# A change to a kernel

A Trainium2 kernel in Tile for eight cores. Each change is traced through the code before it is run; then its result is given, and at the end why.

## The inputs

From the reference program:

~~~python
kernel_name = 'mk_adaln_d1_jaxref_r8_dc744c'
~~~

The reference program's inputs, by name, type and shape, before any split over the cores:

~~~text
L0_attn_x: bfloat16 [16, 512, 128]
L0_attn_W_DKV: bfloat16 [128, 32]
L0_attn_W_UK: bfloat16 [32, 128]
L0_attn_W_UV: bfloat16 [32, 128]
L0_attn_W_UQ: bfloat16 [128, 128]
L0_attn_W_O: bfloat16 [128, 128]
L0_ffn_wqkv: bfloat16 [2, 128, 1536]
L0_ffn_q_scale: bfloat16 [2, 64]
L0_ffn_k_scale: bfloat16 [2, 64]
L0_ffn_wo: bfloat16 [2, 512, 128]
L0_ffn_ln_g: bfloat16 [2, 128]
L0_ffn_ln_b: bfloat16 [2, 128]
L0_ffn_w1: bfloat16 [2, 128, 682]
L0_ffn_b1: bfloat16 [2, 682]
L0_ffn_w2: bfloat16 [2, 341, 128]
L0_ffn_b2: bfloat16 [2, 128]
L0_c: bfloat16 [16, 128]
L0_wmod: bfloat16 [128, 768]
~~~

## The kernel

This version passes the check below. Parts that the changes do not touch are left out, as marked.

~~~python
import numpy as np
import ml_dtypes
from concourse import mybir
BF = mybir.dt.bfloat16
F32 = mybir.dt.float32
F16 = mybir.dt.float16
AF = mybir.ActivationFunctionType
ALU = mybir.AluOpType
MESH = ("core_a", "core_b", "hbm")
T = 512
HID = 341
CH = [(0, 128), (128, 128), (256, 85)]
def input_shard_spec():
    return {"L0_attn_x": (MESH, None, None), "L0_c": (MESH, None)}
def _tables():
    half = np.arange(0, 64, 2, dtype=np.float64)
    inv = 1.0 / 10000.0 ** (half / 64)
    t = np.arange(T, dtype=np.float64)
    fr = t[:, None] * inv[None, :]
    base = (half + 0.4 * 64) / (1.4 * 64)
    power = (t - T // 2) / 32.0
    sc = base[None, :] ** power[:, None]
    cos, sin = np.cos(fr), np.sin(fr)
    out = np.stack([np.tile(m.T, (4, 1)) for m in (cos * sc, sin * sc, cos / sc, sin / sc)], 1)
    return out.astype(np.float32).astype(ml_dtypes.bfloat16)
def _consts():
    eye = np.eye(128)
    cen = eye - 1.0 / 128
    mean = np.full((128, 128), 1.0 / 128)
    ones = np.ones((128, 128))
# ... lines 31 to 36 left out
    ind = np.zeros((128, 32))
    rep = np.zeros((128, 128))
    lom = np.zeros((128, 1))
# ... lines 40 to 46 left out
    am = np.zeros((64, 128))
    bm = np.zeros((64, 64))
    am[0, 0:63] = 1
    am0 = np.zeros((64, 128))
# ... lines 51 to 57 left out
    neg = np.concatenate([am, am0, bm], 1)
    neg = np.concatenate([neg, neg], 0)
    c = np.concatenate([eye, cen, mean, ones, headmask, onesz, ind, rep, neg, lom], 1)
    return c.astype(np.float32).astype(ml_dtypes.bfloat16)
def kernel(tc, ins, outs):
# ... lines 63 to 70 left out
    PS = bass.MemoryType.PSUM
    V = nc.vector
    A = nc.scalar
    G = nc.gpsimd
    PE = nc.tensor
    ctx = []
    def pool(**kw):
        p = tc.tile_pool(**kw)
        ctx.append(p)
        return p.__enter__()
    cp = pool(name="cp", bufs=1)
    wk = pool(name="wk", bufs=1)
    nc.scalar.preload_act_table_set("natural_log_exp_and_others")
    con = cp.tile([128, con_np.shape[1]], BF, name="con")
    xr = [cp.tile([128, 4, 128], BF, name=f"xr{b}") for b in range(2)]
    crow = cp.tile([2, 128], BF, name="crow")
    w_uq = cp.tile([128, 128], BF, name="w_uq")
    w_dkv4 = cp.tile([128, 4, 32], BF, name="w_dkv4")
    w_uk = cp.tile([32, 128], BF, name="w_uk")
    w_uv = cp.tile([32, 128], BF, name="w_uv")
    w_o = cp.tile([128, 128], BF, name="w_o")
    wmod = wk.tile([128, 4, T], BF, tag="u1", name="u", bufs=2)[:].rearrange("p i t -> p (i t)")[:, 0:768]
    tab = wk.tile([128, 4, T], BF, tag="bs1", name="bs", bufs=1)
    wraw = wk.tile([128, 4, T], BF, tag="a0", name="a", bufs=2)[:].rearrange("p (l n) t -> p l (n t)", l=2)
    wv = cp.tile([128, 2, 512], BF, name="wv")
    wo = cp.tile([128, 2, 4, 128], BF, name="wo")
    w1 = wk.tile([128, 4, T], BF, tag="a1", name="a", bufs=2)[:].rearrange("p i t -> p (i t)")[:, 0:1364].rearrange("p (l n) -> p l n", l=2)
    w2 = cp.tile([128, 2, 3, 128], BF, name="w2")
    vrow = cp.tile([26, 128], BF, name="vrow")
# ... lines 100 to 122 left out
    Vz = [cp.tile([128, 4, 16, 32], F16, name=f"Vz{b}") for b in range(2)]
# ... lines 124 to 127 left out
        qs, ks = ins["L0_ffn_q_scale"], ins["L0_ffn_k_scale"]
# ... lines 129 to 142 left out
    eye = con[:, 0:128]
    cen = con[:, 128:256]
    mean = con[:, 256:384]
    ones = con[:, 384:512]
    hmask = con[:, 512:528]
    onesz = con[:, 528:656]
    ind = con[:, 656:688]
    rep = con[:, 688:816]
    am = con[:, 816:944]
    am0 = con[:, 944:1072]
    eps = cp.tile([128, 2], F32, name="eps")
    V.memset(eps[:, 0:1], 1e-5)
    V.memset(eps[:, 1:2], 15.0 * float(np.log(2.0)))
    pa = tc.tile_pool(name="pa", bufs=6, space=PS)
    pac = tc.tile_pool(name="pac", bufs=1, space=PS)
    mpool = pa.__enter__()
    acc = pac.__enter__()
    cur = {0: (mpool, "m"), 1: (mpool, "m")}
    def ps(b, shape=(128, 512), dt=F32):
        p, tag = cur[b]
        return p.tile(list(shape), dt, tag=tag, name="m")
    def w(b, tag, shape, dt, bufs=1):
        return wk.tile(list(shape), dt, tag=f"{tag}{b}", name=tag, bufs=bufs)
    def ln(b, srcs, dst, gamma=None, beta=None):
        xc = ps(b)
        for n, src in enumerate(srcs):
            PE.matmul(xc[:, :], lhsT=cen, rhs=src, start=n == 0, stop=n == len(srcs) - 1)
        sq = w(b, "lnsq", [128, T], BF)
        A.activation(sq[:], xc[:, :], AF.Square)
        yield
        vr = ps(b)
        PE.matmul(vr[:, :], lhsT=mean, rhs=sq[:], start=True, stop=True)
        rs = w(b, "lnr", [128, T], F32)
# ... lines 176 to 184 left out
    xT = [cp.tile([128, T], BF, name=f"xT{b}") for b in range(2)]
    def xpose(b):
        p = ps(b, [128, 4, 128], BF)
        for c in range(4):
            PE.transpose(p[:, c, :], xr[b][:, c, :], eye)
        V.tensor_copy(out=xT[b][:].rearrange("f (p c) -> f p c", c=4), in_=p[:].rearrange("f c p -> f p c"))
    mod = cp.tile([128, 6, 2], F32, name="mod")
    gg = cp.tile([128, 2, 2], F32, name="gg")
    def modulation():
        vp = ps(0, [128, 2], BF)
        PE.transpose(vp[:, :], crow[:, :], con[0:2, 0:2])
        cc = cp.tile([128, 2], F32, name="cc")
        V.tensor_copy(out=cc[:], in_=vp[:, :])
        e1 = cp.tile([128, 2], F32, name="e1")
        A.activation(e1[:], cc[:], AF.Exp, scale=-1.0)
        V.tensor_scalar(out=e1[:], in0=e1[:], scalar1=1.0, scalar2=None, op0=ALU.add)
        V.reciprocal(e1[:], e1[:])
        sf = cp.tile([128, 2], F32, name="sf")
        V.tensor_tensor(out=sf[:], in0=e1[:], in1=cc[:], op=ALU.mult)
        sc = cp.tile([128, 3, 2], BF, name="sc")
        V.tensor_copy(out=sc[:, 0, :], in_=sf[:])
        V.tensor_tensor(out=sf[:], in0=sf[:], in1=sc[:, 0, :], op=ALU.subtract)
        V.tensor_copy(out=sc[:, 1, :], in_=sf[:])
        V.tensor_tensor(out=sf[:], in0=sf[:], in1=sc[:, 1, :], op=ALU.subtract)
        V.tensor_copy(out=sc[:, 2, :], in_=sf[:])
# ... lines 210 to 213 left out
        V.tensor_copy(out=mod[:], in_=mp[:, :, :])
        V.tensor_scalar(out=mod[:, 1:5:3, :], in0=mod[:, 1:5:3, :], scalar1=1.0, scalar2=None, op0=ALU.add)
    def gates():
        g1 = cp.tile([128, 2, 2], F32, name="g1")
        gr = mod[:, 2:6:3, :]
        V.tensor_scalar(out=g1[:], in0=gr, scalar1=0.0, scalar2=2.0, op0=ALU.is_ge, op1=ALU.mult)
        V.tensor_scalar(out=g1[:], in0=g1[:], scalar1=-1.0, scalar2=None, op0=ALU.add)
        V.tensor_tensor(out=gg[:], in0=gr, in1=g1[:], op=ALU.mult)
        V.tensor_scalar(out=gg[:], in0=gg[:], scalar1=0.25, scalar2=None, op0=ALU.max)
        V.tensor_tensor(out=gg[:], in0=gg[:], in1=g1[:], op=ALU.mult)
    wt = cp.tile([128, 512], F16, name="wt")
    def fold():
        V.tensor_copy(out=w_dkv4[:, 1:4, :], in_=w_dkv4[:, 0:1, :].broadcast_to([128, 3, 32]))
        tp = ps(0, [128, 128], BF)
        PE.transpose(tp[:, :], w_uq[:], eye)
        uqT = cp.tile([128, 128], BF, name="uqT")
        V.tensor_copy(out=uqT[:], in_=tp[:, :])
        tp = ps(0, [128, 32], BF)
        PE.transpose(tp[:, :], w_uk[:], con[0:32, 0:32])
        ukT = cp.tile([128, 32], BF, name="ukT")
        V.tensor_copy(out=ukT[:], in_=tp[:, :])
        ukx = cp.tile([128, 16, 32], BF, name="ukx")
        V.tensor_tensor(out=ukx[:], in0=ukT[:].unsqueeze(1).broadcast_to([128, 16, 32]),
                        in1=hmask.unsqueeze(2).broadcast_to([128, 16, 32]), op=ALU.mult)
        wtp = ps(0)
        PE.matmul(wtp[:, :], lhsT=uqT[:], rhs=ukx[:].rearrange("p h l -> p (h l)"), start=True, stop=True)
        V.tensor_copy(out=wt[:], in_=wtp[:, :])
    SC1 = 1.0 / float(np.sqrt(8.0))
    DS = 2.0 ** -30
    guard = {"on": False, "m": None, "ml": None}
    rmax = [cp.tile([128, T], F32, name=f"rmax{b}") for b in range(2)]
    pz = [cp.tile([128, T], BF, name=f"pz{b}") for b in range(2)]
    mine = [cp.tile([128, T + 16 * b], BF, name=f"mine{b}") for b in range(2)]
    c4s, qts, accs = [None, None], [None, None], [None, None]
    xs2 = [cp.tile([128, T], BF, name=f"x2{b}") for b in range(2)]
    xf = [cp.tile([128, T], F32, name=f"xf{b}") for b in range(2)]
    def prep(b):
        h = w(b, "hm", [128, 3, T], F16)[:, 0, :]
        yield from ln(b, [xT[b][:]], h[:], mod[:, 1, b:b + 1], mod[:, 0, b:b + 1])
        c4 = w(b, "xh", [128, T], F16)
        p = ps(b)
        PE.matmul(p[:, :], lhsT=w_dkv4[:].rearrange("p j l -> p (j l)"), rhs=h[:], start=True, stop=True)
        V.tensor_copy(out=c4[:], in_=p[:, :])
        yield
        qt = w(b, "oT", [128, 4, T], F16)
        for g in range(4):
            p = ps(b)
            PE.matmul(p[:, :], lhsT=wt[:, 128 * g:128 * g + 128], rhs=h[:], start=True, stop=True)
            if b == 0 and g % 2:
                A.activation(qt[:, g, :], p[:, :], AF.Copy)
            else:
                V.tensor_copy(out=qt[:, g, :], in_=p[:, :])
            yield
        p = ps(b, [128, 4, 128])
        for i in range(4):
            PE.matmul(p[:, i, :], lhsT=c4[0:32, 128 * i:128 * i + 128], rhs=w_uv[:], start=True, stop=True)
        src = p[:].rearrange("p i (g j d) -> p i g j d", g=4, j=4)
        for j in range(4):
            V.tensor_copy(out=Vz[b][:, :, j::4, 8 * j:8 * j + 8], in_=src[:, :, :, j, :])
        c4s[b], qts[b] = c4, qt
        yield
    hd = lambda r, j: (j + r) % 4 * 4 + j
# ... lines 276 to 281 left out
    NU = len(units)
    pts = {}
    def S(b, u):
        c4, qt = c4s[b], qts[b]
        banks = [ps(b) for j in range(4)]
# ... lines 287 to 297 left out
        tiles = []
        for j in range(4):
            pt = wk.tile([128, T], BF, tag="pt", name="pt", bufs=14)
# ... lines 301 to 310 left out
    def PV(b, u):
        if u == 0:
            accs[b] = [ps(1 - b) if guard["on"] else acc.tile([128, T], F32, tag=t, name=t) for t in ("nm", "dn")]
        for which in range(2):
            dst = accs[b][which]
            for m in range(len(units[u][0])):
                for j in range(4):
                    h, i, o = units[u][j][m]
                    g = h // 4
                    W = T - 128 * i
                    lhs = Vz[b][:, i, h, :] if which == 0 else onesz[:, 32 * j:32 * j + 32]
                    PE.matmul(dst[32 * g:32 * g + 32, 128 * i:T], lhsT=lhs, rhs=pts[b, u][j][:, o:o + W],
                              start=u == 0, stop=u == NU - 1, skip_group_check=True, tile_position=(0, 32 * g))
    def tail(b):
        nm, dn = accs[b]
        ld = w(b, "ld", [128, T], F32, bufs=2)
        o1 = w(b, "hm", [128, 3, T], F16)[:, 0, :]
        with tc.high_priority():
            A.activation(ld[:], dn[:, :], AF.Ln, scale=DS)
            A.activation(ld[:], ld[:], AF.Exp, scale=-1.0)
            V.scalar_tensor_tensor(out=o1[:], in0=nm[:, :], scalar=DS, in1=ld[:], op0=ALU.mult, op1=ALU.mult)
        if not guard["on"]:
            G.tensor_copy(out=rmax[b][:], in_=ld[:])
        yield
        yield
        p = ps(b)
        PE.matmul(p[:, :], lhsT=w_o[:], rhs=o1[:], start=True, stop=True)
        V.tensor_scalar(out=xs2[b][:], in0=p[:, :], scalar1=gg[:, 0, b:b + 1], scalar2=None, op0=ALU.mult)
        yield
        yield from ln(b, [xT[b][:], xs2[b][:]], xf[b][:], mod[:, 4, b:b + 1], mod[:, 3, b:b + 1])
    neg = cp.tile([128, T], BF, name="neg")
    vc = cp.tile([128, 26], F32, name="vc")
    tabl = [cp.tile([128, 8, T], BF, name=f"tab{l}") for l in range(2)]
    w1g = cp.tile([128, 2, 682], F16, name="w1g")
    b1c = cp.tile([128, 2, 6], F32, name="b1c")
    lbb = cp.tile([128, 2], BF, name="lbb")
    lom = cp.tile([128, 1], F32, name="lom")
    wqk = cp.tile([128, 2, 2, 512], BF, name="wqk")
    def ffn_consts():
        V.tensor_copy(out=neg[:].rearrange("p (w r) -> p w r", w=8), in_=con[:, 1072:1136].unsqueeze(1).broadcast_to([128, 8, 64]))
        V.tensor_copy(out=lom[:], in_=con[:, 1136:1137])
        vp = ps(0, [128, 26], BF)
        PE.transpose(vp[:, :], vrow[:, :], con[0:26, 0:26])
        V.tensor_copy(out=vc[:], in_=vp[:, :])
        yield
        for l in range(2):
            for n in range(2):
                for g in range(2):
                    o = 512 * n + 256 * g
                    V.tensor_copy(out=wqk[:, l, n, 256 * g:256 * g + 256].rearrange("p (h j d) -> p h j d", h=2, j=4),
                                  in_=wraw[:, l, o:o + 256].rearrange("p (j h d) -> p h j d", j=4, h=2))
            yield
        for l in range(2):
            for n in range(2):
                for h in range(2):
                    c = 4 * n + 2 * h + l
                    V.tensor_scalar(out=tabl[l][:, 4 * n + h, :], in0=tab[:, 2 * n, :], scalar1=vc[:, c:c + 1], scalar2=None, op0=ALU.mult)
                    c = 4 * n + 2 * (1 - h) + l
                    V.tensor_scalar(out=tabl[l][:, 4 * n + 2 + h, :], in0=tab[:, 2 * n + 1, :], scalar1=vc[:, c:c + 1], scalar2=2.0 * h - 1.0, op0=ALU.mult, op1=ALU.mult)
                yield
        V.tensor_copy(out=lbb[:], in_=vc[:, 10:12])
        bp = ps(0, [128, 2, 6])
        V.memset(b1c[:], 0.0)
        for l in range(2):
            V.tensor_scalar(out=w1g[:, l, :], in0=w1[:, l, :], scalar1=vc[:, 8 + l:9 + l], scalar2=None, op0=ALU.mult)
            for g in range(2):
                for k, (o, n) in enumerate(CH):
                    PE.matmul(bp[0:n, l, 3 * g + k:3 * g + k + 1], lhsT=w1[:, l, g * HID + o:g * HID + o + n], rhs=lbb[:, l:l + 1], start=True, stop=True)
            for n0, n1, k0, k1 in ((0, 128, 0, 2), (0, 85, 2, 3)):
                v = lambda t: t[:].rearrange("p l (g k) -> p l g k", g=2)[n0:n1, l, :, k0:k1]
                vv = vc[:, 14:26].rearrange("p (l g k) -> p l g k", l=2, g=2)[n0:n1, l, :, k0:k1]
                V.tensor_tensor(out=v(b1c), in0=v(bp), in1=vv, op=ALU.add)
            yield
    def drive(*gens):
        gens = [g for g in gens]
        while gens:
            for g in list(gens):
                try:
                    next(g)
                except StopIteration:
                    gens.remove(g)
    def seq(*gens):
        for g in gens:
            yield from g
    KP, V1, V2 = [], [], []
    hsT = [cp.tile([128, T], F16, name=f"hs{b}") for b in range(2)]
    for b in range(2):
        G.memset(hsT[b][64:128, 0:1], 0.0)
    for b in range(2):
        V1.append(cp.tile([128, 4, T], F16, name=f"V1{b}"))
        V2.append(Vz[b][:].rearrange("p i h m -> p i (h m)"))
        t = cp.tile([128, 4, 64 + T], BF, name=f"KP{b}")
        for i in range(4):
            G.memset(t[:, i, 0:64], 0.0)
        KP.append(t)
    def shift(src, dst):
        A.activation(dst[0:64, :], src[0:64, :], AF.Copy)
        V.tensor_copy(out=dst[64:128, 1:T], in_=src[64:128, 0:T - 1])
    mode = {"dve": True}
    def evac(dst, src):
        if mode["dve"]:
            V.tensor_copy(out=dst, in_=src)
        else:
            A.activation(dst, src, AF.Copy)
    scr = nc.dram_tensor("row_max", [2, 64, 128], BF, kind="Internal")
    scrl = nc.dram_tensor("row_max_local", [2, 64, 64], BF, kind="Internal")
    def attn_max(b):
        c4, qt = c4s[b], qts[b]
        mx = w(b, "nf", [128, T], F32)[:, 0:64]
        for h in range(16):
            j, g = h % 4, h // 4
            r = slice(32 * j, 32 * j + 32)
            for qi in range(4):
                n = 128 * (qi + 1)
                p = ps(b)
                PE.matmul(p[:, 0:n], lhsT=qt[r, g, 128 * qi:n], rhs=c4[r, 0:n], start=True, stop=True)
                sb = w(b, "lnr", [128, T], F32)
                A.activation(sb[:, 0:n], p[:, 0:n], AF.Copy)
                G.affine_select(out=sb[:, n - 128:n], in_=sb[:, n - 128:n], pattern=[[-1, 128]], compare_op=ALU.is_ge, fill=-1e30, base=0, channel_multiplier=1)
                V.tensor_reduce(out=mx[:, 4 * h + qi:4 * h + qi + 1], in_=sb[:, 0:n], op=ALU.max, axis=mybir.AxisListType.X)
        mb = w(b, "nh", [128, T], BF)[:, 0:64]
        V.tensor_scalar(out=mb, in0=mx, scalar1=-1.0, scalar2=None, op0=ALU.mult)
        tp = ps(b, [64, 128], BF)
        PE.transpose(tp[:, :], mb, eye)
        mt = w(b, "nr", [128, T], BF)[0:64, 0:128]
        V.tensor_copy(out=mt, in_=tp[:, :])
        nc.sync.dma_start(out=scr[b, :, :], in_=mt)
        rows = w(b, "bs", [128, 4, T], BF)
        for j in range(4):
            nc.sync.dma_start(out=rows[32 * j:32 * j + 1, :, :], in_=scr[b, :, :].rearrange("(g j q) f -> j g (q f)", g=4, j=4)[j:j + 1])
        guard["m"] = rows
    def local_max(b, q):
        mx = w(b, "nf", [128, T], F32)[:, 0:64]
        for i in range(4):
            for e in range(2):
                r = slice(64 * e, 64 * e + 64)
                for hf in range(2):
                    p = ps(b)
                    PE.matmul(p[0:64, :], lhsT=neg[r, 0:64], rhs=am[r, :].unsqueeze(1).broadcast_to([64, 4, 128]), start=True, stop=False, skip_group_check=True)
                    if hf == 0:
                        PE.matmul(p[0:64, 0:128], lhsT=neg[r, 0:64], rhs=am0[r, :], start=False, stop=False, skip_group_check=True)
                    rj = slice(64 * e + 32 * (i % 2), 64 * e + 32 * (i % 2) + 32)
                    for k in range(4):
                        v = 4 * hf + k
                        for t in (i // 2 * 2, i // 2 * 2 + 1):
                            PE.matmul(p[0:64, 128 * k:128 * k + 128], lhsT=q[rj, t, 64 * v:64 * v + 64], rhs=KP[b][rj, t, 64 * v:64 * v + 128], start=False, stop=True, skip_group_check=True)
                    c = 8 * (2 * i + e) + 4 * hf
                    V.tensor_reduce(out=mx[0:64, c:c + 4], in_=p[0:64, :].rearrange("p (k f) -> p k f", k=4), op=ALU.max, axis=mybir.AxisListType.X)
        mb = w(b, "nh", [128, T], BF)[:, 0:64]
        V.tensor_scalar(out=mb[0:64, :], in0=mx[0:64, :], scalar1=-1.0, scalar2=None, op0=ALU.mult)
        tp = ps(b, [64, 64], BF)
        PE.transpose(tp[:, :], mb[0:64, :], con[0:64, 0:64])
        mt = w(b, "nr", [128, T], BF)[0:64, 0:128]
        V.tensor_copy(out=mt[:, 0:64], in_=tp[:, :])
        nc.sync.dma_start(out=scrl[b, :, :], in_=mt[:, 0:64])
        rows = w(b, "bs", [128, 4, T], BF)
        for j in range(4):
            nc.sync.dma_start(out=rows[32 * j:32 * j + 1, :, :], in_=scrl[b, :, :].rearrange("(i e v) f -> e i (v f)", i=4, e=2)[j // 2:j // 2 + 1])
        guard["ml"] = rows
    def local(b, l):
        hs = hsT[b]
        shift(xf[b][:], hs[:])
        yield
        if l == 0:
            G.memset(V2[b][0:64, 0, :], 0.0)
        ts = []
        sqs = []
        for n in range(2):
            a = w(b, "a", [128, 4, T], BF, bufs=2)
            bs = w(b, "bs", [128, 4, T], BF)
            for i in range(4):
                sq = w(b, "sq", [128, T], BF, bufs=8)
                sqs.append(sq)
                p = ps(b)
                PE.matmul(p[:, :], lhsT=wqk[:, l, n, 128 * i:128 * i + 128], rhs=hs[:], start=True, stop=True)
                evac(a[:, i, :], p[:, :])
                (V if i >= 2 else G).tensor_tensor(out=sq[:], in0=a[:, i, :], in1=a[:, i, :], op=ALU.mult)
                yield
            u = w(b, "u", [128, 4, T], BF, bufs=2)
            gh = lambda t: t[:].rearrange("p (g h) t -> p g h t", g=2)
            tb = lambda t, h: tabl[l][:, 4 * n + 2 * t + h, :].unsqueeze(1).broadcast_to([128, 2, T])
            for h in range(2):
                V.tensor_tensor(out=gh(u)[:, :, h, :], in0=gh(a)[:, :, h, :], in1=tb(0, h), op=ALU.mult)
                V.tensor_tensor(out=gh(bs)[:, :, h, :], in0=gh(a)[:, :, 1 - h, :], in1=tb(1, h), op=ALU.mult)
            V.tensor_tensor(out=u[:], in0=u[:], in1=bs[:], op=ALU.add)
            ts.append(u)
            yield
        for c in range(4):
            p = ps(b)
            PE.matmul(p[:, :], lhsT=hs[:, 128 * c:128 * c + 128], rhs=wv[:, l, :], start=True, stop=True)
            evac(V1[b][:, c, :], p[:, :])
            yield
        nc.sync.dma_start(out=V2[b][64:128, :, :], in_=V1[b][0:64, :, :])
        nc.sync.dma_start(out=V2[b][0:64, 1:4, :], in_=V1[b][64:128, 0:3, :])
        n2 = ps(b)
        for h in range(2):
            for i in range(4):
                PE.matmul(n2[32 * i:32 * i + 32, :], lhsT=ind, rhs=sqs[2 * i + h][:], start=h == 0, stop=h == 1, tile_position=(0, 32 * i), skip_group_check=True)
        nf = w(b, "nf", [128, T], F32)
        V.tensor_scalar(out=nf[:], in0=n2[:, :], scalar1=1e-24, scalar2=None, op0=ALU.max)
        A.activation(nf[:], nf[:], AF.Ln, scale=float(2.0 ** 30))
        A.activation(nf[:], nf[:], AF.Exp, scale=-0.5, bias=eps[:, 1:2])
        nh = w(b, "nh", [128, T], BF)
        V.tensor_copy(out=nh[:], in_=nf[:])
        nr = w(b, "nr", [128, T], BF)
        V.scalar_tensor_tensor(out=nr[:], in0=nh[:], scalar=lom[:, 0:1], in1=nf[:], op0=ALU.mult, op1=ALU.add)
        yield
        for g in range(2):
            for n in range(2):
                i = 2 * n + g
                p = ps(b)
                PE.matmul(p[:, :], lhsT=rep[32 * i:32 * i + 32, :], rhs=nr[32 * i:32 * i + 32, :], start=True, stop=True)
                dst = ts[0][:, 2 * g:2 * g + 2, :] if n == 0 else KP[b][:, 2 * g:2 * g + 2, 64:64 + T]
                V.tensor_tensor(out=dst, in0=p[:, :].unsqueeze(1).broadcast_to([128, 2, T]), in1=ts[n][:, 2 * g:2 * g + 2, :], op=ALU.mult)
                yield
        if guard["on"]:
            local_max(b, ts[0])
        oT = w(b, "oT", [128, 4, T], F16)
        pts = {}
        def LS(i):
            s = [ps(b) for e in range(2)]
            for lhs, c0, c1 in ((am, 0, T), (am0, 0, 64)):
                for e in range(2):
                    r = slice(64 * e, 64 * e + 64)
                    PE.matmul(s[e][:, c0:c1], lhsT=lhs[r, :], rhs=neg[r, c0:c1], start=c1 == T, stop=False, skip_group_check=True)
            rj = [64 * e + 32 * (i % 2) for e in range(2)]
            for t in (i // 2 * 2, i // 2 * 2 + 1):
                for v in range(8):
                    for e in range(2):
                        PE.matmul(s[e][:, 64 * v:64 * v + 64], lhsT=KP[b][rj[e]:rj[e] + 32, t, 64 * v:64 * v + 128],
                                  rhs=ts[0][rj[e]:rj[e] + 32, t, 64 * v:64 * v + 64], start=False, stop=True, skip_group_check=True)
            if guard["on"]:
                for e in range(2):
                    PE.matmul(s[e][:, :], lhsT=ones[rj[e]:rj[e] + 1, :], rhs=guard["ml"][rj[e]:rj[e] + 1, i, :], start=False, stop=True, skip_group_check=True)
            pts[i] = []
            for e in range(2):
                pt = wk.tile([128, T], BF, tag="pt", name="pt", bufs=14)
                A.activation(pt[:], s[e][:, :], AF.Exp, scale=8.0)
                pts[i].append(pt)
        def LPV(i):
            pt = pts[i]
            nm = ps(b)
            dn = ps(b)
            for e in range(2):
                PE.matmul(dn[64 * e:64 * e + 64, :], lhsT=ones[:, 0:64], rhs=pt[e][:], start=True, stop=True, tile_position=(0, 64 * e))
            for v in range(8):
                vt = V1[b] if v % 2 else V2[b]
                for e in range(2):
                    hd = i // 2 * 4 + 2 * e + i % 2
                    PE.matmul(nm[64 * e:64 * e + 64, 64 * v:64 * v + 64], lhsT=vt[:, v // 2, 64 * hd:64 * hd + 64],
                              rhs=pt[e][:, 64 * v:64 * v + 64], start=True, stop=True, tile_position=(0, 64 * e))
            ld = w(b, "ld", [128, T], F32, bufs=2)
            A.activation(ld[:], dn[:, :], AF.Ln, scale=DS)
            A.activation(ld[:], ld[:], AF.Exp, scale=-1.0)
            V.scalar_tensor_tensor(out=oT[:, i, :], in0=nm[:, :], scalar=DS, in1=ld[:], op0=ALU.mult, op1=ALU.mult)
            if not guard["on"]:
                G.tensor_tensor(out=rmax[b][:], in0=rmax[b][:], in1=ld[:], op=ALU.add)
        LS(0)
        yield
        for i in range(4):
            if i < 3:
                LS(i + 1)
                yield
            LPV(i)
            yield
        p = ps(b)
        for i in range(4):
            PE.matmul(p[:, :], lhsT=wo[:, l, i, :], rhs=oT[:, i, :], start=i == 0, stop=i == 3)
        V.tensor_tensor(out=xf[b][:], in0=p[:, :], in1=xf[b][:], op=ALU.add)
        yield
    def check_sums(b):
        G.tensor_scalar(out=pz[b][:], in0=rmax[b][:], scalar1=2.0 ** 60, scalar2=2.0 ** 100, op0=ALU.is_ge, op1=ALU.mult)
        ck = ps(b, [128, 2, 4])
        for k in range(4):
            for n, src in enumerate((hsT[b], pz[b])):
                PE.matmul(ck[:, 0, k:k + 1], lhsT=src[:, 128 * k:128 * k + 128], rhs=ones[:, 0:1], start=n == 0, stop=n == 1)
        f = cp.tile([128, 4], F32, name=f"ckf{b}")
        V.tensor_scalar(out=f[:], in0=ck[:, 0, :], scalar1=2.0 ** 90, scalar2=None, op0=ALU.is_lt)
        fb = cp.tile([128, 4], BF, name=f"ckb{b}")
        V.scalar_tensor_tensor(out=fb[:], in0=ck[:, 0, :], scalar=-2.0 ** 90, in1=f[:], op0=ALU.is_gt, op1=ALU.mult)
        PE.matmul(ck[:, 1, :], lhsT=ones, rhs=fb[:], start=True, stop=True)
        V.tensor_reduce(out=mine[1][:, T + b:T + b + 1], in_=ck[:, 1, :], op=ALU.min, axis=mybir.AxisListType.X)
    def ffn(b, l):
        hs = hsT[b]
        shift(xf[b][:], hs[:])
        xh = w(b, "xh", [128, T], F16)
        yield from ln(b, [hs[:]], xh[:])
        hm = w(b, "hm", [128, 3, T], F16)
        pg = []
        for k, (o, n) in enumerate(CH):
            pg.append(ps(b))
            PE.matmul(pg[k][0:n, :], lhsT=w1g[:, l, HID + o:HID + o + n], rhs=xh[:], start=True, stop=True)
        def gelu(k):
            n = CH[k][1]
            return A.activation(hm[0:n, k, :], pg[k][0:n, :], AF.Gelu, bias=b1c[0:n, l, 3 + k:4 + k])
        with tc.high_priority():
            first = gelu(0).ins
            with tc.issue_after(first):
                mid = gelu(1).ins
            with tc.issue_after(mid):
                last = gelu(2).ins
            if (b, l) != (1, 1):
                with tc.issue_after(last):
                    nc.scalar.preload_act_table_set("natural_log_exp_and_others")
        yield
        for k, (o, n) in enumerate(CH):
            pa_ = ps(b)
            PE.matmul(pa_[0:n, :], lhsT=w1g[:, l, o:o + n], rhs=xh[:], start=True, stop=True)
            V.scalar_tensor_tensor(out=hm[0:n, k, :], in0=pa_[0:n, :], scalar=b1c[0:n, l, k:k + 1], in1=hm[0:n, k, :], op0=ALU.add, op1=ALU.mult)
        yield
        if l == 1 and not guard["on"]:
            check_sums(b)
        p = ps(b)
        for k, (o, n) in enumerate(CH):
            PE.matmul(p[:, :], lhsT=w2[0:n, l, k, :], rhs=hm[0:n, k, :], start=k == 0, stop=k == 2)
        V.scalar_tensor_tensor(out=xf[b][:], in0=p[:, :], scalar=vc[:, 12 + l:13 + l], in1=xf[b][:], op0=ALU.add, op1=ALU.add)
        yield
    G.memset(mine[1][:, T:], 0.0)
    every = [cp.tile([128, 8, T + 16 * b], BF, name=f"every{b}") for b in range(2)]
    def output(b):
        z = w(b, "nf", [128, T], F32)
        V.scalar_tensor_tensor(out=z[:], in0=xf[b][:], scalar=gg[:, 1, b:b + 1], in1=xT[b][:], op0=ALU.mult, op1=ALU.add)
        zb = w(b, "nh", [128, T], BF)
        V.tensor_tensor(out=zb[:], in0=z[:], in1=xs2[b][:], op=ALU.add)
        p = ps(b, [128, 4, 128], BF)
        for c in range(4):
            PE.transpose(p[:, c, :], zb[:].rearrange("f (p c) -> f c p", c=4)[:, c, :], eye)
        V.tensor_copy(out=mine[b][:, 0:T].rearrange("p (c f) -> p c f", c=4), in_=p[:, :, :])
        with tc.collective(replica_groups=[list(range(8))], shared_outs=[every[b][:]], sems=1) as cc:
            (recv,) = cc.sems
            cc.remote_dma_broadcast_einops(every[b][:], mine[b][:], remote_sem=recv, repeat="R p f -> S p R f")
            cc.wait_inc(recv, 16, acquire=[every[b][:]])
        nc.sync.dma_start(out=out.rearrange("(r b) (p c) f -> b p r (c f)", b=2, c=4)[b], in_=every[b][:, :, 0:T])
        yield
    PEO = {mybir.EngineType.PE}
    def startup():
        modulation()
        yield
        fold()
        yield
        xpose(1)
        gates()
        vdma(nc.sync)
        yield
    def steps(g, n):
        for _ in range(n):
            try:
                next(g)
            except StopIteration:
                return
    def every_n(main, side, n, start=0):
        for k, _ in enumerate(main):
            if k >= start:
                steps(side, n)
    f0 = seq(*(f(0, l) for l in range(2) for f in (local, ffn)), output(0))
    f1 = seq(*(f(1, l) for l in range(2) for f in (local, ffn)), output(1))
    xpose(0)
    drive(prep(0), startup())
    side = seq(prep(1), ffn_consts())
    s0 = seq(tail(0), f0)
    with tc.manual_schedule(engines=PEO):
        for q in range(2 * NU + 2):
            if q < 2 * NU:
                S(*divmod(q, NU))
            if q >= 2:
                PV(*divmod(q - 2, NU))
            if q < NU + 1:
                steps(side, 2)
            else:
                steps(s0, 1 if q < NU + 5 else 2)
        drive(side)
        drive(tail(1))
    pac.__exit__(None, None, None)
    pa.__exit__(None, None, None)
    pb = [tc.tile_pool(name=f"pb{b}", bufs=4, space=PS, reuse_waits="tile") for b in range(2)]
    cur.update({b: (pb[b].__enter__(), f"m{b}") for b in range(2)})
    mode["dve"] = False
    drive(s0, f1)
    okm = cp.tile([128, 1], F32, name="okm")
    V.tensor_reduce(out=okm[:], in_=every[1][:, :, T:T + 2], op=ALU.min, axis=mybir.AxisListType.XY)
    bad = cp.tile([1, 1], mybir.dt.int32, name="bad")
    V.tensor_scalar(out=bad[:], in0=okm[0:1, :], scalar1=127.5, scalar2=None, op0=ALU.is_lt)
    _, (rv,) = nc.values_load_multi_w_load_instructions(bad[0:1, 0:1], min_val=0, max_val=1)
    with tc.If(rv > 0):
        guard["on"] = True
        for b in range(2):
            G.memset(Vz[b][:], 0.0)
            drive(prep(b))
            attn_max(b)
            for u in range(NU):
                S(b, u)
                PV(b, u)
            drive(tail(b))
            for l in range(2):
                drive(local(b, l))
                drive(ffn(b, l))
            drive(output(b))
    for b in (1, 0):
        pb[b].__exit__(None, None, None)
    for p in reversed(ctx):
        p.__exit__(None, None, None)
~~~

## The check

Each version is built for the chip and then run in the instruction-level simulator with its race detector on. The run must end, and the outputs must be finite and agree with the reference within bounds. A version can fail by a data race, a semaphore race, a deadlock, NaN or inf, wrong values, a read of memory that it has not written, or a refusal by the build. The simulator fills memory that was never written with NaN and refuses most reads of bytes that still belong to an earlier tile. Tile gives a tile its slot at its first write; tiles of one tag take their slots in the order in which the code first writes them, while other ready work may be reordered; a deadlock over slots is found when the kernel is built.

## Change 1, to the kernel above

~~~diff
--- before.py
+++ after.py
@@ -467,7 +467,8 @@
         for j in range(4):
             nc.sync.dma_start(out=rows[32 * j:32 * j + 1, :, :], in_=scrl[b, :, :].rearrange("(i e v) f -> e i (v f)", i=4, e=2)[j // 2:j // 2 + 1])
         guard["ml"] = rows
-    def local(b, l):
+    st = [None, None]
+    def local(b, l, first=False):
         hs = hsT[b]
         shift(xf[b][:], hs[:])
         yield
@@ -475,9 +476,12 @@
             G.memset(V2[b][0:64, 0, :], 0.0)
         ts = []
         sqs = []
+        st[b] = {"a": [], "bs": [], "u": ts, "sq": sqs}
         for n in range(2):
             a = w(b, "a", [128, 4, T], BF, bufs=2)
             bs = w(b, "bs", [128, 4, T], BF)
+            st[b]["a"].append(a)
+            st[b]["bs"].append(bs)
             for i in range(4):
                 sq = w(b, "sq", [128, T], BF, bufs=8)
                 sqs.append(sq)
@@ -502,6 +506,8 @@
             yield
         nc.sync.dma_start(out=V2[b][64:128, :, :], in_=V1[b][0:64, :, :])
         nc.sync.dma_start(out=V2[b][0:64, 1:4, :], in_=V1[b][64:128, 0:3, :])
+        if first:
+            return
         n2 = ps(b)
         for h in range(2):
             for i in range(4):
@@ -662,12 +668,10 @@
         for k, _ in enumerate(main):
             if k >= start:
                 steps(side, n)
-    f0 = seq(*(f(0, l) for l in range(2) for f in (local, ffn)), output(0))
-    f1 = seq(*(f(1, l) for l in range(2) for f in (local, ffn)), output(1))
     xpose(0)
     drive(prep(0), startup())
     side = seq(prep(1), ffn_consts())
-    s0 = seq(tail(0), f0)
+    s0 = seq(tail(0), local(0, 0, first=True))
     with tc.manual_schedule(engines=PEO):
         for q in range(2 * NU + 2):
             if q < 2 * NU:
@@ -679,13 +683,322 @@
             else:
                 steps(s0, 1 if q < NU + 5 else 2)
         drive(side)
-        drive(tail(1))
+        drive(s0, tail(1))
     pac.__exit__(None, None, None)
     pa.__exit__(None, None, None)
-    pb = [tc.tile_pool(name=f"pb{b}", bufs=4, space=PS, reuse_waits="tile") for b in range(2)]
-    cur.update({b: (pb[b].__enter__(), f"m{b}") for b in range(2)})
     mode["dve"] = False
-    drive(s0, f1)
+    pbk = tc.tile_pool(name="pbk", bufs=7, space=PS, reuse_waits="tile")
+    pbx = tc.tile_pool(name="pbx", bufs=1, space=PS, reuse_waits="tile")
+    bpool = pbk.__enter__()
+    xpool = pbx.__enter__()
+    banks = [bpool.tile([128, T], F32, tag="k", name="k") for _ in range(7)]
+    tasks, order_of, bank_of = [], {}, {}
+    last_w, last_r = {}, {}
+    LAT = 0.17
+    def task(eng, fn, r=(), w_=(), alloc=(), lat=LAT):
+        deps = set()
+        for k in r:
+            if k in last_w:
+                deps.add(last_w[k])
+        for k in w_:
+            if k in last_w:
+                deps.add(last_w[k])
+            deps.update(last_r.get(k, ()))
+        t = len(tasks)
+        deps.discard(t)
+        tasks.append(dict(eng=eng, fn=fn, deps=deps, alloc=tuple(alloc), lat=lat, uses=[k for k in (*r, *w_) if k[0] == "ps"]))
+        for k in r:
+            last_r.setdefault(k, []).append(t)
+        for k in w_:
+            last_w[k] = t
+            last_r[k] = []
+        return t
+    nid = [0]
+    def vb(n=1):
+        nid[0] += n
+        return [("ps", nid[0] - n + i) for i in range(n)]
+    def B(v):
+        return banks[bank_of[v]]
+    def cp_any(dst, src):
+        def f(e):
+            if e == "A":
+                A.activation(dst, src() if callable(src) else src, AF.Copy)
+            else:
+                V.tensor_copy(out=dst, in_=src() if callable(src) else src)
+        return f
+    for b in range(2):
+        if st[b] is None:
+            st[b] = {"a": [w(b, "a", [128, 4, T], BF, bufs=2) for _ in range(2)], "u": [w(b, "u", [128, 4, T], BF, bufs=2) for _ in range(2)],
+                     "bs": [w(b, "bs", [128, 4, T], BF)] * 2, "sq": [w(b, "sq", [128, T], BF, bufs=8) for _ in range(8)]}
+        st[b].update(nf=w(b, "nf", [128, T], F32), nh=w(b, "nh", [128, T], BF), nr=w(b, "nr", [128, T], BF), oT=w(b, "oT", [128, 4, T], F16),
+                     lnsq=w(b, "lnsq", [128, T], BF), lnr=w(b, "lnr", [128, T], F32), xh=w(b, "xh", [128, T], F16), hm=w(b, "hm", [128, 3, T], F16),
+                     ld=[w(b, "ld", [128, T], F32, bufs=2) for _ in range(2)], pt=[wk.tile([128, T], BF, tag="pt", name="pt", bufs=14) for _ in range(6)])
+    MM = 0.38
+    def t_shift(b):
+        task({"A": 0.52, "V": 0.36}, cp_any(hsT[b][0:64, :], xf[b][0:64, :]), [("xf", b)], [("hs0", b)])
+        task({"V": 0.34}, lambda e: V.tensor_copy(out=hsT[b][64:128, 1:T], in_=xf[b][64:128, 0:T - 1]), [("xf", b)], [("hs1", b)])
+    def t_qk(b, l, n, i):
+        a, sq = st[b]["a"][n], st[b]["sq"][4 * n + i]
+        HS = [("hs0", b), ("hs1", b)]
+        (p,) = vb()
+        task({"P": MM}, lambda e: PE.matmul(B(p)[:, :], lhsT=wqk[:, l, n, 128 * i:128 * i + 128], rhs=hsT[b][:], start=True, stop=True), HS, [p], [p])
+        task({"A": 0.48, "V": 0.6}, cp_any(a[:, i, :], lambda: B(p)[:, :]), [p], [("a", b, n, i)])
+        task({"G": 1.1, "V": 0.34}, lambda e: (V if e == "V" else G).tensor_tensor(out=sq[:], in0=a[:, i, :], in1=a[:, i, :], op=ALU.mult),
+             [("a", b, n, i)], [("sq", b, n, i)])
+    def t_rope(b, l, n):
+        a, bs, u = st[b]["a"][n], st[b]["bs"][n], st[b]["u"][n]
+        gh = lambda t: t[:].rearrange("p (g h) t -> p g h t", g=2)
+        tb = lambda t, h: tabl[l][:, 4 * n + 2 * t + h, :].unsqueeze(1).broadcast_to([128, 2, T])
+        for h in range(2):
+            task({"V": 0.6}, lambda e, h=h: V.tensor_tensor(out=gh(u)[:, :, h, :], in0=gh(a)[:, :, h, :], in1=tb(0, h), op=ALU.mult),
+                 [("a", b, n, h), ("a", b, n, 2 + h)], [("u", b, n, 0, h), ("u", b, n, 1, h)])
+            task({"V": 0.6}, lambda e, h=h: V.tensor_tensor(out=gh(bs)[:, :, h, :], in0=gh(a)[:, :, 1 - h, :], in1=tb(1, h), op=ALU.mult),
+                 [("a", b, n, 1 - h), ("a", b, n, 3 - h)], [("bs", b, h)])
+            k = [("u", b, n, 0, h), ("u", b, n, 1, h)]
+            task({"V": 0.6}, lambda e, h=h: V.tensor_tensor(out=gh(u)[:, :, h, :], in0=gh(u)[:, :, h, :], in1=gh(bs)[:, :, h, :], op=ALU.add), [*k, ("bs", b, h)], k)
+    def t_v(b, l):
+        for c in range(4):
+            (p,) = vb()
+            task({"P": MM}, lambda e, c=c, p=p: PE.matmul(B(p)[:, :], lhsT=hsT[b][:, 128 * c:128 * c + 128], rhs=wv[:, l, :], start=True, stop=True),
+                 [("hs0", b), ("hs1", b)], [p], [p])
+            task({"A": 0.48, "V": 0.6}, cp_any(V1[b][:, c, :], lambda p=p: B(p)[:, :]), [p], [("V1", b, c)])
+        v1 = [("V1", b, c) for c in range(4)]
+        task({"S": 0.6}, lambda e: nc.sync.dma_start(out=V2[b][64:128, :, :], in_=V1[b][0:64, :, :]), v1, [("V2a", b)], lat=2.2)
+        task({"S": 0.6}, lambda e: nc.sync.dma_start(out=V2[b][0:64, 1:4, :], in_=V1[b][64:128, 0:3, :]), v1, [("V2b", b)], lat=2.2)
+    def t_norm(b, l):
+        S_ = st[b]
+        nf, nh, nr, sqs, ts = S_["nf"], S_["nh"], S_["nr"], S_["sq"], S_["u"]
+        (n2,) = vb()
+        def f(e):
+            for h in range(2):
+                for i in range(4):
+                    PE.matmul(B(n2)[32 * i:32 * i + 32, :], lhsT=ind, rhs=sqs[2 * i + h][:], start=h == 0, stop=h == 1, tile_position=(0, 32 * i), skip_group_check=True)
+        task({"P": 0.9}, f, [("sq", b, n, i) for n in range(2) for i in range(4)], [n2], [n2])
+        task({"V": 0.6}, lambda e: V.tensor_scalar(out=nf[:], in0=B(n2)[:, :], scalar1=1e-24, scalar2=None, op0=ALU.max), [n2], [("nf", b)])
+        task({"A": 0.52}, lambda e: A.activation(nf[:], nf[:], AF.Ln, scale=float(2.0 ** 30)), [("nf", b)], [("nf", b)])
+        task({"A": 0.62}, lambda e: A.activation(nf[:], nf[:], AF.Exp, scale=-0.5, bias=eps[:, 1:2]), [("nf", b)], [("nf", b)])
+        task({"V": 0.34}, lambda e: V.tensor_copy(out=nh[:], in_=nf[:]), [("nf", b)], [("nh", b)])
+        task({"V": 0.66}, lambda e: V.scalar_tensor_tensor(out=nr[:], in0=nh[:], scalar=lom[:, 0:1], in1=nf[:], op0=ALU.mult, op1=ALU.add),
+             [("nf", b), ("nh", b)], [("nr", b)])
+        for g in range(2):
+            for n in range(2):
+                i = 2 * n + g
+                (p,) = vb()
+                task({"P": 0.3}, lambda e, i=i, p=p: PE.matmul(B(p)[:, :], lhsT=rep[32 * i:32 * i + 32, :], rhs=nr[32 * i:32 * i + 32, :], start=True, stop=True),
+                     [("nr", b)], [p], [p])
+                dst = ts[0][:, 2 * g:2 * g + 2, :] if n == 0 else KP[b][:, 2 * g:2 * g + 2, 64:64 + T]
+                uk = [("u", b, n, g, 0), ("u", b, n, g, 1)]
+                task({"V": 1.13}, lambda e, n=n, g=g, p=p, dst=dst: V.tensor_tensor(out=dst, in0=B(p)[:, :].unsqueeze(1).broadcast_to([128, 2, T]), in1=ts[n][:, 2 * g:2 * g + 2, :], op=ALU.mult),
+                     [p, *uk], uk if n == 0 else [("KP", b, g)])
+    def t_attn(b, l):
+        S_ = st[b]
+        oT, ts = S_["oT"], S_["u"]
+        def LS(i):
+            g = i // 2
+            s_ = vb(2)
+            rj = [64 * e + 32 * (i % 2) for e in range(2)]
+            def f(_):
+                for lhs, c0, c1 in ((am, 0, T), (am0, 0, 64)):
+                    for e in range(2):
+                        r = slice(64 * e, 64 * e + 64)
+                        PE.matmul(B(s_[e])[:, c0:c1], lhsT=lhs[r, :], rhs=neg[r, c0:c1], start=c1 == T, stop=False, skip_group_check=True)
+                for t in (2 * g, 2 * g + 1):
+                    for v in range(8):
+                        for e in range(2):
+                            PE.matmul(B(s_[e])[:, 64 * v:64 * v + 64], lhsT=KP[b][rj[e]:rj[e] + 32, t, 64 * v:64 * v + 128],
+                                      rhs=ts[0][rj[e]:rj[e] + 32, t, 64 * v:64 * v + 64], start=False, stop=True, skip_group_check=True)
+            task({"P": 1.2}, f, [("u", b, 0, g, 0), ("u", b, 0, g, 1), ("KP", b, g)], s_, s_)
+            for e in range(2):
+                k = (2 * i + e) % 6
+                task({"A": 0.48}, lambda _, e=e, k=k: A.activation(S_["pt"][k][:], B(s_[e])[:, :], AF.Exp, scale=8.0), [s_[e]], [("pt", b, k)])
+        def LPV(i):
+            nm, dn = vb(2)
+            ks = [(2 * i + e) % 6 for e in range(2)]
+            ld = S_["ld"][i % 2]
+            def f(_):
+                pt = [S_["pt"][k] for k in ks]
+                for e in range(2):
+                    PE.matmul(B(dn)[64 * e:64 * e + 64, :], lhsT=ones[:, 0:64], rhs=pt[e][:], start=True, stop=True, tile_position=(0, 64 * e))
+                for v in range(8):
+                    vt = V1[b] if v % 2 else V2[b]
+                    for e in range(2):
+                        hd = i // 2 * 4 + 2 * e + i % 2
+                        PE.matmul(B(nm)[64 * e:64 * e + 64, 64 * v:64 * v + 64], lhsT=vt[:, v // 2, 64 * hd:64 * hd + 64],
+                                  rhs=pt[e][:, 64 * v:64 * v + 64], start=True, stop=True, tile_position=(0, 64 * e))
+            task({"P": 1.0}, f, [("pt", b, ks[0]), ("pt", b, ks[1]), ("V2a", b), ("V2b", b)] + [("V1", b, c) for c in range(4)], [nm, dn], [nm, dn])
+            task({"A": 0.48}, lambda _: A.activation(ld[:], B(dn)[:, :], AF.Ln, scale=DS), [dn], [("ld", b, i % 2)])
+            task({"A": 0.52}, lambda _: A.activation(ld[:], ld[:], AF.Exp, scale=-1.0), [("ld", b, i % 2)], [("ld", b, i % 2)])
+            task({"V": 0.6}, lambda _: V.scalar_tensor_tensor(out=oT[:, i, :], in0=B(nm)[:, :], scalar=DS, in1=ld[:], op0=ALU.mult, op1=ALU.mult),
+                 [nm, ("ld", b, i % 2)], [("oT", b, i)])
+            task({"G": 1.2}, lambda _: G.tensor_tensor(out=rmax[b][:], in0=rmax[b][:], in1=ld[:], op=ALU.add), [("ld", b, i % 2), ("rm", b)], [("rm", b)])
+        LS(0)
+        for i in range(4):
+            if i < 3:
+                LS(i + 1)
+            LPV(i)
+        (p,) = vb()
+        def f(e):
+            for i in range(4):
+                PE.matmul(B(p)[:, :], lhsT=wo[:, l, i, :], rhs=oT[:, i, :], start=i == 0, stop=i == 3)
+        task({"P": 4 * MM}, f, [("oT", b, i) for i in range(4)], [p], [p])
+        task({"V": 0.65}, lambda e: V.tensor_tensor(out=xf[b][:], in0=B(p)[:, :], in1=xf[b][:], op=ALU.add), [p, ("xf", b)], [("xf", b)])
+    def t_ffn(b, l):
+        S_ = st[b]
+        hs, sq, rs, xh, hm = hsT[b], S_["lnsq"], S_["lnr"], S_["xh"], S_["hm"]
+        t_shift(b)
+        xc, vr = vb(2)
+        task({"P": MM}, lambda e: PE.matmul(B(xc)[:, :], lhsT=cen, rhs=hs[:], start=True, stop=True), [("hs0", b), ("hs1", b)], [xc], [xc, vr])
+        task({"A": 0.48}, lambda e: A.activation(sq[:], B(xc)[:, :], AF.Square), [xc], [("lnsq", b)])
+        task({"P": MM}, lambda e: PE.matmul(B(vr)[:, :], lhsT=mean, rhs=sq[:], start=True, stop=True), [("lnsq", b)], [vr])
+        task({"A": 0.57}, lambda e: A.activation(rs[:], B(vr)[:, :], AF.Ln, bias=eps[:, 0:1]), [vr], [("lnr", b)])
+        task({"A": 0.52}, lambda e: A.activation(rs[:], rs[:], AF.Exp, scale=-0.5), [("lnr", b)], [("lnr", b)])
+        task({"V": 0.6}, lambda e: V.tensor_tensor(out=xh[:], in0=B(xc)[:, :], in1=rs[:], op=ALU.mult), [xc, ("lnr", b)], [("xh", b)])
+        pg = vb(3)
+        def f(e):
+            for k, (o, n) in enumerate(CH):
+                PE.matmul(B(pg[k])[0:n, :], lhsT=w1g[:, l, HID + o:HID + o + n], rhs=xh[:], start=True, stop=True)
+        task({"P": 3 * MM}, f, [("xh", b)], pg, pg)
+        def fg(e):
+            for k, (o, n) in enumerate(CH):
+                A.activation(hm[0:n, k, :], B(pg[k])[0:n, :], AF.Gelu, bias=b1c[0:n, l, 3 + k:4 + k])
+            if (b, l) != (1, 1):
+                nc.scalar.preload_act_table_set("natural_log_exp_and_others")
+        task({"A": 4.3}, fg, pg, [("hm", b, k) for k in range(3)], lat=-1.1)
+        for k, (o, n) in enumerate(CH):
+            (p,) = vb()
+            task({"P": MM}, lambda e, p=p, o=o, n=n: PE.matmul(B(p)[0:n, :], lhsT=w1g[:, l, o:o + n], rhs=xh[:], start=True, stop=True), [("xh", b)], [p], [p])
+            task({"V": 0.66}, lambda e, p=p, k=k, n=n: V.scalar_tensor_tensor(out=hm[0:n, k, :], in0=B(p)[0:n, :], scalar=b1c[0:n, l, k:k + 1], in1=hm[0:n, k, :], op0=ALU.add, op1=ALU.mult),
+                 [p, ("hm", b, k)], [("hm", b, k)])
+        (p,) = vb()
+        def f2(e):
+            for k, (o, n) in enumerate(CH):
+                PE.matmul(B(p)[:, :], lhsT=w2[0:n, l, k, :], rhs=hm[0:n, k, :], start=k == 0, stop=k == 2)
+        task({"P": 3 * MM}, f2, [("hm", b, k) for k in range(3)], [p], [p])
+        task({"V": 0.66}, lambda e: V.scalar_tensor_tensor(out=xf[b][:], in0=B(p)[:, :], scalar=vc[:, 12 + l:13 + l], in1=xf[b][:], op0=ALU.add, op1=ALU.add), [p, ("xf", b)], [("xf", b)])
+        if l == 1:
+            (c,) = vb()
+            f_ = cp.tile([128, 4], F32, name=f"ckf{b}")
+            fb = cp.tile([128, 4], BF, name=f"ckb{b}")
+            ck = lambda j: B(c)[:, 4 * j:4 * j + 4]
+            task({"G": 0.9}, lambda e: G.tensor_scalar(out=pz[b][:], in0=rmax[b][:], scalar1=2.0 ** 60, scalar2=2.0 ** 100, op0=ALU.is_ge, op1=ALU.mult), [("rm", b)], [("pz", b)])
+            def fc(e):
+                for k in range(4):
+                    for n, src in enumerate((hs, pz[b])):
+                        PE.matmul(ck(0)[:, k:k + 1], lhsT=src[:, 128 * k:128 * k + 128], rhs=ones[:, 0:1], start=n == 0, stop=n == 1)
+            task({"P": 0.9}, fc, [("pz", b), ("hs0", b), ("hs1", b)], [c], [c])
+            def fd(e):
+                V.tensor_scalar(out=f_[:], in0=ck(0), scalar1=2.0 ** 90, scalar2=None, op0=ALU.is_lt)
+                V.scalar_tensor_tensor(out=fb[:], in0=ck(0), scalar=-2.0 ** 90, in1=f_[:], op0=ALU.is_gt, op1=ALU.mult)
+            task({"V": 0.35}, fd, [c], [("fb", b)])
+            (c2,) = vb()
+            task({"P": 0.15}, lambda e: PE.matmul(B(c2)[:, 0:4], lhsT=ones, rhs=fb[:], start=True, stop=True), [("fb", b)], [c2], [c2])
+            task({"V": 0.15}, lambda e: V.tensor_reduce(out=mine[1][:, T + b:T + b + 1], in_=B(c2)[:, 0:4], op=ALU.min, axis=mybir.AxisListType.X), [c2], [("mine", 1, b)])
+    G.memset(V2[1][0:64, 0, :], 0.0)
+    def gather(b):
+        with tc.collective(replica_groups=[list(range(8))], shared_outs=[every[b][:]], sems=1) as cc:
+            (recv,) = cc.sems
+            cc.remote_dma_broadcast_einops(every[b][:], mine[b][:], remote_sem=recv, repeat="R p f -> S p R f")
+            cc.wait_inc(recv, 16, acquire=[every[b][:]])
+        nc.sync.dma_start(out=out.rearrange("(r b) (p c) f -> b p r (c f)", b=2, c=4)[b], in_=every[b][:, :, 0:T])
+    def t_out(b):
+        S_ = st[b]
+        z, zb = S_["nf"], S_["nh"]
+        task({"V": 0.6}, lambda e: V.scalar_tensor_tensor(out=z[:], in0=xf[b][:], scalar=gg[:, 1, b:b + 1], in1=xT[b][:], op0=ALU.mult, op1=ALU.add), [("xf", b)], [("nf", b)])
+        task({"V": 0.6}, lambda e: V.tensor_tensor(out=zb[:], in0=z[:], in1=xs2[b][:], op=ALU.add), [("nf", b)], [("nh", b)])
+        hold = {}
+        def f(e):
+            hold["p"] = p = xpool.tile([128, 4, 128], BF, tag="x", name="x")
+            for c in range(4):
+                PE.transpose(p[:, c, :], zb[:].rearrange("f (p c) -> f c p", c=4)[:, c, :], eye)
+        task({"P": 0.5}, f, [("nh", b)], [("xp", b)])
+        task({"V": 0.6}, lambda e: V.tensor_copy(out=mine[b][:, 0:T].rearrange("p (c f) -> p c f", c=4), in_=hold["p"][:, :, :]), [("xp", b)], [("mine", b, 2)])
+        task({"G": 6.0}, lambda e: gather(b), [("mine", b, 2)] + ([("mine", 1, 0), ("mine", 1, 1), ("gat",)] if b else []), [("gat",)])
+    for l in range(2):
+        for b in range(2):
+            if (b, l) != (0, 0):
+                t_shift(b)
+                for n in range(2):
+                    for i in range(4):
+                        t_qk(b, l, n, i)
+                    t_rope(b, l, n)
+                t_v(b, l)
+            t_norm(b, l)
+            t_attn(b, l)
+            t_ffn(b, l)
+    t_out(0)
+    t_out(1)
+    def place():
+        N = len(tasks)
+        succ = [[] for _ in range(N)]
+        for t, k in enumerate(tasks):
+            for d in k["deps"]:
+                succ[d].append(t)
+        rank = [0.0] * N
+        for t in reversed(range(N)):
+            k = tasks[t]
+            rank[t] = min(k["eng"].values()) + max([k["lat"] + rank[x] for x in succ[t]], default=0.0)
+        left = [len(k["deps"]) for k in tasks]
+        refs = {}
+        for k in tasks:
+            for v in set(k["uses"]):
+                refs[v] = refs.get(v, 0) + 1
+        free = {e: 0.0 for e in "APVGS"}
+        bank_t = {i: 0.0 for i in range(len(banks))}
+        ready_t = [0.0] * N
+        ready = [t for t in range(N) if left[t] == 0]
+        vend = {}
+        seq_ = []
+        while ready:
+            best = None
+            cands = []
+            for t in ready:
+                k = tasks[t]
+                base = ready_t[t]
+                if k["alloc"]:
+                    if len(bank_t) < len(k["alloc"]):
+                        continue
+                    base = max(base, sorted(bank_t.values())[len(k["alloc"]) - 1])
+                e = min(k["eng"], key=lambda x: max(base, free[x]) + k["eng"][x])
+                cands.append((max(base, free[e]), t, e))
+            m = min(cands)
+            cs = [c for c in cands if c[2] == m[2] and c[0] <= m[0] + 0.06]
+            start, t, e = max(cs, key=lambda c: (rank[c[1]], -c[1]))
+            k = tasks[t]
+            for v in k["alloc"]:
+                i = min(bank_t, key=lambda x: bank_t[x])
+                del bank_t[i]
+                bank_of[v] = i
+            end = start + k["eng"][e]
+            gap = start - free[e]
+            free[e] = end
+            for v in set(k["uses"]):
+                refs[v] -= 1
+                vend[v] = max(vend.get(v, 0.0), end)
+                if refs[v] == 0:
+                    bank_t[bank_of[v]] = vend[v] + LAT
+            ready.remove(t)
+            for x in succ[t]:
+                left[x] -= 1
+                ready_t[x] = max(ready_t[x], end + k["lat"])
+                if left[x] == 0:
+                    ready.append(x)
+            seq_.append((start, len(seq_), t, e, gap))
+        assert len(seq_) == N
+        return seq_
+    plan = place()
+    ET = mybir.EngineType
+    with tc.manual_schedule(engines={ET.PE, ET.Activation, ET.DVE, ET.Pool}):
+        for _, _, t, e, gap in plan:
+            k = tasks[t]
+            if e == "P" and k["alloc"] and gap > 0.3:
+                for _ in range(min(0, int(gap / 0.3))):
+                    PE.matmul(B(k["alloc"][0])[:, :], lhsT=ones, rhs=con[:, 0:512], start=True, stop=True)
+            k["fn"](e)
+    pbx.__exit__(None, None, None)
+    pbk.__exit__(None, None, None)
+    pbf = tc.tile_pool(name="pbf", bufs=8, space=PS, reuse_waits="tile")
+    cur.update({b: (pbf.__enter__() if b == 0 else cur[0][0], "mf") for b in range(1)})
+    cur[1] = cur[0]
     okm = cp.tile([128, 1], F32, name="okm")
     V.tensor_reduce(out=okm[:], in_=every[1][:, :, T:T + 2], op=ALU.min, axis=mybir.AxisListType.XY)
     bad = cp.tile([1, 1], mybir.dt.int32, name="bad")
@@ -705,7 +1018,6 @@
                 drive(local(b, l))
                 drive(ffn(b, l))
             drive(output(b))
-    for b in (1, 0):
-        pb[b].__exit__(None, None, None)
+    pbf.__exit__(None, None, None)
     for p in reversed(ctx):
         p.__exit__(None, None, None)
~~~

### Trace

1. The hunks, in order.
   - `local` gains `first`. It records its tiles in `st[0]`: `a` (tag a0, bufs=2), `bs` (tag bs0, default bufs=1), `u` (u0, bufs=2) and `sq` (sq0, bufs=8).
   - With `first` set, `local` returns after the two V2 DMAs.
   - `f0` and `f1` go. `s0` becomes `seq(tail(0), local(0, 0, first=True))`, drained by `drive(s0, tail(1))`.
   - The pools `pb0` and `pb1` go. `pbk` (7 PSUM slots, seven tiles in `banks`) and `pbx` (1 slot) replace them.
   - A task list with `r`/`w_`/`alloc` keys, a Python placer and an emission loop follow, under manual schedule for PE, Activation, DVE and Pool.
   - Tiles for the rest of the local attention and FFN are created once and kept in `st`.
   - `pbf` (8 slots) serves the guarded branch, and the exits are adapted.

2. PSUM space. `pac` and `pa` are closed before `pbk` and `pbx` open. 7 + 1 tiles of one 2 KiB bank each give 8 banks, which the PSUM page of the Trainium skill states as the total. `pbx` carries tag `x`, with two tiles one after the other: `t_out(0)` then `t_out(1)`. The first is last read by the V copy into `mine[0]`, and nothing there waits on the second. `pbf` opens after both have closed. The space fits.

3. Could two virtual banks live in one physical tile at once? `place` deletes a bank from `bank_t` on `alloc` and returns it only at `refs[v] == 0`, after the last user has been placed. In `t_ffn`, the first task takes `[xc, vr]` together although it writes only `xc`, and `vr` is written later by its own P task. Emission follows `seq_` order, so each reader of a bank is traced before the next writer, and dependencies come from traced accesses on the tile. The line `bank_t[bank_of[v]] = vend[v] + LAT` closes this.

4. Are the task keys complete? In `t_rope`, the bs multiply for h reads `("a", b, n, 1 - h)` and `("a", b, n, 3 - h)`, which matches `gh(a)[:, :, 1 - h, :]`. It writes `("bs", b, h)`, one key for both n, so n=1 waits on the reader of n=0. In `t_attn`, `("pt", b, k)` has k = (2i+e) % 6: LS(0) takes 0,1, LS(1) 2,3, LS(2) 4,5, and LS(3) takes 0,1 again after LPV(0) has been registered as a reader. For the V2 DMAs at l=1, `last_r` holds the l=0 LPV tasks. These keys only choose the emission order, and they keep it valid.

5. Who writes what the first (0,0) tasks read? `t_norm(0, 0)` reads `sqs` from `st[0]["sq"]`, eight tiles written by `local(0, 0, first=True)`, and `ts` from `st[0]["u"]`, two tiles written there. `V1[0]` and `V2[0]` are filled before the `return`. The zero block `V2[1][0:64, 0, :]`, formerly set inside `local(1, 0)`, is now set by `G.memset(V2[1][0:64, 0, :], 0.0)`, traced after `PV(1, ·)`. `xf[0]` comes from `tail(0)`. All of these are present.

6. Next, slots of the kept tiles. The old code made a fresh tile at each use, so each one's life ended within one `local` or `ffn`. The new code keeps handles over both layers. By tag:
   - a0: two tiles and bufs=2, both written at l=0 and again at l=1. Two slots suffice once `wraw` is done.
   - u0: two tiles and bufs=2.
   - sq0: eight tiles and bufs=8.
   - pt: 6 + 6 = 12 tiles against 14 slots, once the earlier ones have been read.
   - ld: two tiles and bufs=2, after `tail`.
   - nf, nh, nr, oT, lnsq, lnr, xh, hm: one kept tile each, with bufs=1.
   - bs1: `[w(b, "bs", [128, 4, T], BF)] * 2` is one tile named twice. It fits one slot after `tab` has been read in `ffn_consts`.

7. That leaves bs0, which does not go through the `* 2` line. `st[0]` is already set, so `if st[b] is None` skips it. For b=0 the list comes from `local`: inside `for n in range(2)` runs `bs = w(b, "bs", [128, 4, T], BF)` and then `st[b]["bs"].append(bs)`. With `bufs=1` as the default of `w`, trip n=0 makes tile X and trip n=1 makes tile Y, both under tag bs0 with one slot. Does X end before Y is first written?

8. Accesses of X run by hand. At l=0, n=0, V writes `gh(bs)[:, :, h, :]` for h = 0, 1, then reads it in `u[:] + bs[:]`. At l=0, n=1, the same happens on Y, so Y's first write needs the only slot. Later, for (b, l) = (0, 1), the loop `if (b, l) != (0, 0)` calls `t_rope(0, 1, 0)`, which takes `bs = st[b]["bs"][n]` with n=0, and that is X. Two V multiplies write X again and two V adds read it. Then `t_rope(0, 1, 1)` takes Y. So X's last accessor comes long after Y's first write.

9. When does X give up its slot? A tile's release depends on all of its accessors, and the whole trace is known when scheduling happens at the exit of the context. X's release therefore comes after the adds of `t_rope(0, 1, 0)`. Y's first write, at l=0, n=1, waits for that release.

10. Does that wait close on itself? Backwards from the add of `t_rope(0, 1, 0)`: it reads `u[0]`, made from `a[0]` of l=1, which is evacuated from a matmul on `hsT[0]`. That is shifted from `xf[0]`, written by the last step of `t_ffn(0, 0)`. That step follows `t_attn(0, 0)`, whose scores read `KP[0]`, written from `ts[1]`, which is `u[1]` of l=0. That `u[1]` is finished by `V.tensor_tensor(out=u[:], in0=u[:], in1=bs[:], op=ALU.add)` with bs = Y. So Y's first write waits on X's release, and X's release waits on data made from Y. No reordering opens the ring, since every link is a data dependence or the single slot.

11. Could bs0 hold more than one slot? The tag is `f"{tag}{b}"`, and all calls for "bs" give no `bufs`. The pool `wk` has bufs=1 as well, and `tab` sits under bs1, not bs0. The guarded `rows` tiles come under bs0 later still and also use one slot. So there is one slot for X and Y.

12. Remaining places, briefly. `cp_any` on Activation or V reads PSUM and writes SBUF, and both engines may do so. The G tasks other than `gather` read `a`, `ld` and `rmax` in SBUF only, consistent with GpSimd having no PSUM access. `min(0, int(gap / 0.3))` gives zero filler matmuls. `lambda _: ...` inside `LPV` captures `i` as that function's own argument. `check_sums` is not reached in the unguarded path, and its replacement writes `mine[1][:, T + b:T + b + 1]` before `gather(1)` through the `("mine", 1, b)` keys. None of these fails earlier.

13. Weighing. The one fault found is the pair of bs0 tiles in a single slot, with the first used again in layer 1. It is certain on every schedule and is met while the kernel is being built, before any value is computed. The left-out parts of `_consts` and `vdma` do not touch tag bs0 in any printed line. The forecast is a slot deadlock found at build.

Verdict before the run: it deadlocks (chance of passing: 6 in 100).

### Result

The version deadlocked.

~~~text
concourse.bass_interp.DeadlockException: Deadlock detected!
Tile bs_1138 (needed by I-1193, InstTensorTensor from kernel.py::498) is waiting for a slot of tag 'bs0' of pool 'wk' (bufs=1); all of that tag's slots are held by bs_1010.
If the tiles on a line above must be live at the same time, raise bufs= for their tag or give some of them another tag.
Core 0, ins I-1196, InstTensorTensor from kernel.py::499 deadlocked waiting for instruction I-1193, InstTensorTensor from kernel.py::498 to complete in instruction I-1196
Core 0, ins I-1196, InstTensorTensor from kernel.py::499 deadlocked waiting for instruction I-1195, InstTensorTensor from kernel.py::498 to complete in instruction I-1196
Core 0, ins I-1353, InstTensorTensor from kernel.py::791 deadlocked waiting for instruction I-1196, InstTensorTensor from kernel.py::499 to complete in instruction I-1353
Core 0, ins I-1363, InstTensorTensor from kernel.py::753 deadlocked waiting for instruction I-1353, InstTensorTensor from kernel.py::791 to start in instruction I-1363
Core 0, ins I-1364, InstTensorTensor from kernel.py::755 deadlocked waiting for instruction I-1363, InstTensorTensor from kernel.py::753 to start in instruction I-1364
Core 0, ins I-1369, InstMatmult from kernel.py::808 deadlocked waiting for instruction I-1353, InstTensorTensor from kernel.py::791 to complete in instruction I-1369
Core 0, ins I-1370, InstMatmult from kernel.py::808 deadlocked waiting for instruction I-1353, InstTensorTensor from kernel.py::791 to complete in instruction I-1370
Core 0, ins I-1370, InstMatmult from kernel.py::808 deadlocked waiting for instruction I-1369, InstMatmult from kernel.py::808 to start in instruction I-1370
Core 0, ins I-1371, InstMatmult from kernels/kernel.p
~~~

## Trying a fix

Steps 7 to 10 found it: bs_1010 is X, the holder of 'bs0', and bs_1138 is Y, whose first write I-1193 waits. The repair must leave X unused after layer 0; `t_rope` already orders both halves through one key, so keeping only Y suffices.

~~~diff
--- before.py
+++ after.py
@@ -482,5 +482,5 @@
             bs = w(b, "bs", [128, 4, T], BF)
             st[b]["a"].append(a)
-            st[b]["bs"].append(bs)
+            st[b]["bs"] = [bs] * 2
             for i in range(4):
                 sq = w(b, "sq", [128, T], BF, bufs=8)
~~~

X now ends at the layer 0 add of n=0, so Y can take the slot and serves both halves of layer 1, as batch 1 already does. The key `("bs", b, h)` makes n=1 wait for the n=0 add. Tag bs0 stays at one slot and no space is added. What remains is a fault hidden behind the build: the gathers under manual Pool order, a reused bank, or the wider pool in the guarded branch. Chance of passing: 80 in 100.

The patched version passed the check.

The run confirms that keeping only the second tile removes the slot cycle, and that nothing hidden behind the build fails the check; the patched version was not run on a chip. The patch cures the fault. It keeps the whole change and gives up no overlap, since tag `bs0` has one slot anyway. Indexing `t_rope` with the last element of `st[b]["bs"]` would serve as well. The text before the run says that the repair must leave X unused after layer 0, which is too strict: as the message says, more `bufs` for the tag or a tag of its own for one tile would also break the ring, if SBUF has the room.

## Why change 1 failed

A tile holds its slot until its last access in the whole trace, so of two tiles that share one slot, the first must not be used again by work that depends on the second. That `bs0` has one slot is shown by the code, where `w` defaults to `bufs=1`, and by the message, which also names the holder. In the passing kernel each call of `local` made fresh tiles, and the `n=0` one was last read by its own `u[:] + bs[:]`.

On a chip. The build stops while the instructions are being ordered, so no program exists and nothing reaches a chip.

The trace in hindsight. The forecast was right, and by the real cause. Steps 7 to 10 decided it, and the message confirms the tag, `bufs=1` and the holder.

Step 12 is too wide in one clause: `cp_any` does not always read PSUM, since `t_shift` passes it `xf[b][0:64, :]` in SBUF, which both engines may read as well, so nothing in the forecast changes. The ring was not followed through every listed instruction, but the printed part agrees with step 10.

The open doubts of steps 2, 3, 4 and 12 about banks, keys and engines are settled for the simulator only, by the patched version, which passed with those lines as printed. Steps 11 and 13 assumed nothing unseen uses tag `bs0`.

To carry over. When a change keeps handles to tiles that were made afresh on each pass, count for each tag how many tiles are live at once, each from its first write to its last access, and compare that with `bufs`. Include those made in a loop by a helper with a default of one slot.
